# A change to a kernel

A Trainium2 kernel in raw Bass. Each change is traced through the code before it is run; then its result is given, and at the end why.

## The inputs

From the reference program:

~~~python
kernel_name = 'mk_pixart_resid_d1_seqx_r2_bda9a6'
~~~

The reference program's inputs, by name, type and shape:

~~~text
x: float32 [4, 1024, 512]
cond_1024: float32 [4, 512]
ctx_1024: float32 [4, 1024, 512]
L0_xcond_q_mu: float32 [1, 1, 512]
L0_xcond_q_logsig: float32 [1, 1, 512]
L0_xcond_lnkv_g: float32 [512]
L0_xcond_lnkv_b: float32 [512]
L0_xcond_lnq_g: float32 [512]
L0_xcond_lnq_b: float32 [512]
L0_xcond_lnm_g: float32 [512]
L0_xcond_lnm_b: float32 [512]
L0_xcond_lnp_g: float32 [512]
L0_xcond_lnp_b: float32 [512]
L0_xcond_wk: float32 [512, 512]
L0_xcond_bk: float32 [512]
L0_xcond_wv: float32 [512, 512]
L0_xcond_bv: float32 [512]
L0_xcond_wq: float32 [512, 512]
L0_xcond_bq: float32 [512]
L0_xcond_wu: float32 [512, 512]
L0_xcond_bu: float32 [512]
L0_xcond_w1: float32 [512, 512]
L0_xcond_b1: float32 [512]
L0_xcond_w2: float32 [512, 512]
L0_xcond_b2: float32 [512]
L0_ffn_w_router: float32 [512]
L0_ffn_W_qkv: float32 [1536, 512]
L0_ffn_W_out: float32 [512, 512]
L0_ffn_g1: float32 [512]
L0_ffn_g2: float32 [512]
L0_ffn_W1: float32 [1365, 512]
L0_ffn_W2: float32 [1365, 512]
L0_ffn_W3: float32 [512, 1365]
~~~

## The kernel

This version passes the check below. Parts that the changes do not touch are left out, as marked.

~~~python
import concourse.bass as bass
from concourse import mybir
import numpy as np
B, S, D, P = 4, 1024, 512, 128
C = D // P
NT = S // P
ROUNDS = 3
EPS_ATTN = 1e-8
LN_EPS = 1e-5
RMS_EPS = 1e-6
LOGIT_SCALE = 1.0 / (D ** -0.5)
CAP = 256
QT = CAP // P
H, HD = 16, 32
DFF = 1365
FC = -(-DFF // P)
HALF = B * CAP // 2
HT = HALF // P
AHEAD = 4
RING = 4
SKIP = 1.0e6
NEG = -1.0e30
# ... lines 23 to 32 left out
def build(nc, a):
    sems = {}
    def sem(name):
        if name not in sems:
            sems[name] = nc.alloc_semaphore(name)
        return sems[name]
# ... lines 39 to 45 left out
    score_d = scratch("score_d", [B, S])
    x1_d = scratch("x1_d", [B * S, D])
    tok_d = scratch("tok_d", [B * CAP, 1], i32)
    kT_d = scratch("kT_d", [B, 2, P, C, S])
    v_d = scratch("v_d", [B, 2, P, NT, D])
    s0_d = scratch("s0_d", [B, S, D])
    w1 = [at("w1h", [P, C, D], 0, f32r), at("w1l", [P, C, D], 8 * KB, f32r)]
    w2 = [at("w2h", [P, C, D], 16 * KB, f32r), at("w2l", [P, C, D], 24 * KB, f32r)]
    kT = [at("kTh", [P, C, S], 32 * KB, f32r), at("kTl", [P, C, S], 48 * KB, f32r)]
    v = [at("vh", [P, NT, D], 64 * KB, f32r), at("vl", [P, NT, D], 80 * KB, f32r)]
    zT = [at("zTh", [P, C, S], 96 * KB, f32r), at("zTl", [P, C, S], 112 * KB, f32r)]
# ... lines 57 to 70 left out
    colacc = at("colacc", [P, S], OR + 14 * KB)
# ... lines 72 to 87 left out
    score_row = at("score_row", [P, S], 48 * KB)
    unread = at("unread", [P, S], 52 * KB)
# ... lines 90 to 106 left out
    score = small("score", [P, NT])
# ... lines 108 to 140 left out
    qk = at("qk", [P, 2, 8, CAP], 16 * KB)
    yy0 = at("yy0", [P, QT, D], 80 * KB)
    hn = at("hn", [P, QT, D], 84 * KB)
    hT = [at("hTh", [P, C, CAP], 88 * KB, f32r), at("hTl", [P, C, CAP], 92 * KB, f32r)]
    stg_l = at("stg_l", [P, NT, D], 96 * KB)
    yyr = at("yyr", [P, (B - 1) * QT, D], 112 * KB)
    prb = [at(f"prb{k}", [P, 2, 3 * P], 128 * KB + 3 * KB * k) for k in range(3)]
    prb.append(at("prb3", [P, 2, 3 * P], 198 * KB))
    pT = at("pT", [P, 2, 2, 3 * P], 137 * KB)
    oT = [at("oTh", [P, C, CAP], 144 * KB, f32r), at("oTl", [P, C, CAP], 148 * KB, f32r)]
# ... lines 151 to 154 left out
    last_row = at("last_row", [P, S], 164 * KB)
    place = [at("place0", [P, 4, CAP], 164 * KB, f32r), at("place1", [P, 4, CAP], OR + 6 * KB, f32r)]
    places = at("places", [P, CAP], 185 * KB)
# ... lines 158 to 168 left out
    mask = at("mask", [P, 3 * P], 188 * KB)
    h2T = [at("h2Th", [P, C, B * CAP], 168 * KB, f32r), at("h2Tl", [P, C, B * CAP], 96 * KB, f32r)]
# ... lines 171 to 181 left out
    def bank(i):
        return ps[:, i, :]
# ... lines 184 to 190 left out
    ALL = slice(None)
    def cut(j, n=P):
        return slice(j * n, (j + 1) * n)
    QS = 1.0 / (HD ** 0.5)
    SAMPLE = ROUNDS * NT
    ALL_TILES = B * SAMPLE
    SPLITS = NT + 2
    SUMS = NT + 1
    EARLY = 6
    PARTS = (slice(0, EARLY), slice(EARLY, NT))
    def split_step(j, part=None):
# ... lines 202 to 214 stand in the diff
    QE = (0, 4, 1, 5, 2, 6, 3, 7)
    UNIT_BANK = {x: 5 + (k + 1 if k < 2 else k - 1) % 3 for k, x in enumerate(UNITS)}
    UNIT_BANK.update({("O", B - 1, 0): 5, ("O", B - 1, 1): 6})
    UNIT_BANK.update({("N", q, t): (7, 4)[t] for q in (B - 2, B - 1) for t in range(QT)})
    N_AFTER = {4: B - 2, 6: B - 1}
    def unit_read(x):
        kind, q, k = x
        if kind == "S":
            return "score_ready", B * NT + 1
        if kind == "I":
            return "idx_ready", B * 2
        name, n = {"T": ("h_split", QT), "Q": ("qk_read", 8), "V": ("vq_read", QT), "O": ("y_ready", QT),
                   "N": ("hf_ready", QT)}[kind]
        return name, q * n + k + 1
    def unit_before(x):
        k = UNITS.index(x)
# ... lines 231 to 251 left out
    def routed_sp(sp):
# ... lines 253 to 256 left out
        sp.wait_ge(sem("vq_done"), B * QT)
        sp.wait_ge(sem("qk_done"), B * 8)
# ... lines 259 to 269 left out
    def routed_pe_units(pe):
# ... lines 271 to 274 left out
        def bank_free(x):
            if unit_before(x):
                pe.wait_ge(sem(unit_read(unit_before(x))[0]), unit_read(unit_before(x))[1])
        def T(q, t):
# ... lines 279 to 303 stand in the diff
            nc.tensor.transpose(bank(UNIT_BANK["S", B - 1, 0])[0:NT, 0:P], score[:, :], ident[:, :])\
                .then_inc(sem("colsum_done"), 1)
        def I():
            bank_free(("I", B - 1, 0))
            pe.wait_ge(sem("counted"), (B - 1) * (3 * NT + 2) + 3 * NT + 1 + NT)
            pe.wait_ge(sem("consts"), 4 + 2 * C + 1)
            out = bank(UNIT_BANK["I", B - 1, 0])
            for t in range(QT):
                for j in range(NT):
# ... lines 313 to 330 stand in the diff
            else:
# ... lines 332 to 358 stand in the diff
                for k in range(3):
                    last = nc.tensor.transpose(bank(2 + g)[:, cut(k)], prb[n % 4][:, g, cut(k)], ident[:, :])
            last.then_inc(sem("turned"), 1)
        def values(c):
            q, e = divmod(c, EB)
            pe.wait_ge(sem("pT_ready"), 2 * c + 2)
# ... lines 365 to 368 left out
            for k in range(2):
                for h in range(4):
                    p_ = pT[:, h // 2, h % 2, :]
                    out = bank(4)[32 * h:32 * h + HD, :]
                    cs = cut(4 * e + h, HD)
                    if k == 0:
                        nc.tensor.matmul(out[:, 0:CAP], vt[q % 2][:, 0, cs], p_[:, 0:CAP], start=True, stop=False)
                    else:
                        last = nc.tensor.matmul(out[:, P:CAP], vt[q % 2][:, 1, cs], p_[:, CAP:], start=False, stop=True)
            last.then_inc(sem("o_done"), 2)
        def up(m, k, cs=range(C)):
            if k == 0 and cs[0] == 0:
                pe.wait_ge(sem("fw_split"), 3 * m + 2)
                if m >= 2:
                    pe.wait_ge(sem("gu_ready"), m - 1)
            if (m, k) == (0, 0):
                pe.wait_ge(sem("h2_split"), 2 * QT)
            if cs[0] == 0 and (m == 0 or (m, k) == (1, 0)):
                x = last_unit(up_banks(m)[k])
                pe.wait_ge(sem(unit_read(x)[0]), unit_read(x)[1])
            if (m, k) == (1, 1):
                pe.wait_ge(sem("o_split"), B * EB)
            if m == 2:
                pe.wait_ge(sem("y_ready"), TL + k + 1)
            if m - 1 in N_AFTER and k == 0:
                pe.wait_ge(sem("hf_ready"), (N_AFTER[m - 1] + 1) * QT)
            w = (u1, u2)[k]
# ... lines 396 to 402 stand in the diff
            pe.wait_ge(sem("fw_split"), 3 * (m + 1))
            pe.wait_ge(sem("gu_split"), m + 1)
            if ch == 0 and h:
                pe.wait_ge(sem("fo_ready"), HT)
            if m == 0:
                pe.wait_ge(sem("masked_ready"), PAIRS)
                pe.wait_ge(sem("pT_ready"), PAIRS)
            for t in range(HT):
                last = mm3(pe, bank(t), pair(guT, ALL, m % 2, cut(t)), pair(u3, ALL, m % RING, ALL),
                           ch == 0, ch == FC - 1)
                if ch == FC - 1:
# ... lines 414 to 448 stand in the diff
                if i == 1:
                    Q(2, 7)
# ... lines 451 to 509 stand in the diff
        down(0)
        up(1, 1)
        O(3, 0); O(3, 1)
        down(1)
        up(2, 0); up(2, 1)
        for m in range(3, CHUNKS):
            if m == FC:
                pe.wait_ge(sem("h2_split"), B * QT)
            up(m, 0); up(m, 1)
            if m in N_AFTER:
                N(N_AFTER[m], 0); N(N_AFTER[m], 1)
            down(m - 1)
        down(CHUNKS - 1)
    def routed_act_early(act, normalize):
        A = nc.scalar
        def queries_hi():
            act.wait_ge(sem("qw_in"), 3 * 16)
            act.wait_ge(sem("upd_done"), ALL_TILES)
# ... lines 528 to 535 left out
        def norm_gathered(q):
            act.wait_ge(sem("nm_g"), 4 * q + 4)
            for t in range(QT):
                tt = q * QT + t
                normalize("g", yrow(tt), yrow(tt), tt).then_inc(sem("xg_normed"), 1)
        def norm_rows(q):
            act.wait_ge(sem("rq_ready"), 4 * q + 4)
            for t in range(QT):
                tt = q * QT + t
                act.wait_ge(sem("xg_normed"), tt + 1)
                A.activation(hn[:, t, :], yrow(tt), ACT.Copy, scale=rq[:, tt % 4, 0:1]).then_inc(sem("hn_ready"), 1)
        def h_hi(q, t):
            act.wait_ge(sem("tr_h"), q * QT + t + 1)
            A.activation(hT[0][:, :, cut(t)], bank(UNIT_BANK["T", q, t]).rearrange("p (c n) -> p c n", c=C), ACT.Copy)\
                .then_inc(sem("h_hi"), 1)
        return queries_hi, values_hi, norm_gathered, norm_rows, h_hi
    def chunk_done(engine, m):
        h, ch = divmod(m, FC)
# ... lines 554 to 557 left out
    def routed_act(act, normalize, norm_gathered, norm_rows, h_hi):
        A = nc.scalar
        def qk_out(q, u):
            act.wait_ge(sem("qk_done"), q * 8 + u + 1)
            A.activation(qk[:, q % 2, QE[u], :], bank(UNIT_BANK["Q", q, u])[:, 0:CAP], ACT.Copy).then_inc(sem("qk_read"), 1)
        def v_out(q, t):
            act.wait_ge(sem("vq_done"), q * QT + t + 1)
            A.activation(vt[q % 2][:, t, :], bank(UNIT_BANK["V", q, t]), ACT.Copy).then_inc(sem("vq_read"), 1)
        def exps(n):
            act.wait_ge(sem("masked_ready"), n + 1)
            i = n % HP
            for g in range(2):
                h = 2 * i + g
                for t, cs in enumerate((slice(0, P), slice(P, 3 * P))):
                    A.activation(prb[n % 4][:, g, cs], prb[n % 4][:, g, cs], ACT.Exp, bias=nmax[:, h, t:t + 1], scale=-1.0,
                                 accum_out=psums[:, h, t:t + 1]).then_inc(sem("pexp_ready"), 1)
        def keep(n):
# ... lines 575 to 577 left out
            A.activation(pT[:, n % 2, :, :], ps[:, 2:4, 0:3 * P], ACT.Copy).then_inc(sem("pT_ready"), 1)
        def o_hi(c):
            q, e = divmod(c, EB)
            act.wait_ge(sem("o_done"), 2 * c + 2)
            if q:
                act.wait_ge(sem("proj_done"), q * QT)
            A.activation(oT[0][:, e, :], bank(4)[:, 0:CAP], ACT.Copy).then_inc(sem("o_hi"), 1)
# ... lines 585 to 593 left out
        def split_hi(m):
            r = m % RING
            act.wait_ge(sem(f"fw_in{r}"), (m // RING + 1) * 3 * 16)
            if m >= RING:
                chunk_done(act, m - RING)
            A.activation(u1[0][:, r, :, :], wst1[:, r, :, :], ACT.Copy).then_inc(sem("fw_hi"), 1)
            A.activation(u2[0][:, r, :, :], wst2[:, r, :, :], ACT.Copy).then_inc(sem("fw_hi"), 1)
            A.activation(u3[0][:, r, :], wst3[:, r, :], ACT.Copy).then_inc(sem("fw_hi"), 1)
# ... lines 602 to 604 left out
        def gate_hi(m):
            r = m % 2
            act.wait_ge(sem("gu_ready"), m + 1)
# ... lines 608 to 614 left out
                    act.wait_ge(sem("ssf_ready"), q * QT + t)
                A.activation(sqj[:, :], yrow(q * QT + t), ACT.Square, accum_out=ssq[:, 4 + t:5 + t])\
                    .then_inc(sem("ssf_ready"), 1)
# ... lines 618 to 706 stand in the diff
                if i == 1:
# ... lines 708 to 713 stand in the diff
                    qk_out(3, 3)
# ... lines 715 to 720 stand in the diff
                    again_hi(1)
                if i == 3:
                    split_hi(1)
                if i == 5:
                    silu(0)
                if i == 6:
                    gate_hi(0)
        split_hi(2)
        o_hi(B * EB - 1)
        silu(1); gate_hi(1)
        split_hi(3)
        act.wait_ge(sem("tr_h2"), 2 * QT)
        norm_again(2)
        split_hi(RING)
        for m in range(2, CHUNKS):
# ... lines 736 to 738 left out
            if m + RING - 1 < CHUNKS:
                split_hi(m + RING - 1)
            if m == 4:
                act.wait_ge(sem("tr_h2"), TL)
                norm_again(3)
    def routed_dve_early(dve, stats):
        V = nc.vector
# ... lines 746 to 753 left out
        def h_lo(q, t):
            dve.wait_ge(sem("h_hi"), q * QT + t + 1)
            V.tensor_tensor(hT[1][:, :, cut(t)], bank(UNIT_BANK["T", q, t]).rearrange("p (c n) -> p c n", c=C),
                            hT[0][:, :, cut(t)].bitcast(f32), ALU.subtract).then_inc(sem("h_split"), 1)
        return queries_lo, gathered_stats, h_lo
    def routed_dve(dve, gathered_stats, h_lo, last_x1, scores, count_tokens, rank_tokens):
        V = nc.vector
        def invert(n):
            i = n % HP
            dve.wait_ge(sem("pexp_ready"), 4 * n + 4)
# ... lines 764 to 775 stand in the diff
            e = c % EB
            dve.wait_ge(sem("o_hi"), c + 1)
            V.tensor_tensor(oT[1][:, e, :], bank(4)[:, 0:CAP], oT[0][:, e, :].bitcast(f32), ALU.subtract)\
                .then_inc(sem("o_split"), 1)
        def add_row(q, t):
            dve.wait_ge(sem("proj_done"), q * QT + t + 1)
            V.tensor_tensor(yrow(q * QT + t), bank(UNIT_BANK["O", q, t]), yrow(q * QT + t), ALU.add)\
                .then_inc(sem("y_ready"), 1)
        def squares(q):
            for t in range(QT):
# ... lines 786 to 788 left out
                elif q:
# ... lines 790 to 792 left out
        def scale_turned(q, t):
            dve.wait_ge(sem("tr_h2"), q * QT + t + 1)
            V.tensor_tensor(hf[:, t, :, :], bank(UNIT_BANK["N", q, t]).rearrange("p (c n) -> p c n", c=C),
# ... lines 796 to 811 left out
        def gate(m):
            r = m % 2
            dve.wait_ge(sem("sil_ready"), m + 1)
            V.tensor_tensor(gu[:, r, :], sil[:, r, :], bank(up_banks(m)[1]), ALU.mult).then_inc(sem("gu_ready"), 1)
# ... lines 816 to 828 left out
        def score(j):
            scores(B - 1, j, tbuf[:, 0, :])
        def wo_lo(c):
            dve.wait_ge(sem("w_hi"), 2 + 2 * C + 1)
            V.tensor_tensor(wo[1][:, c, :], wo_st[:, c, :], wo[0][:, c, :].bitcast(f32), ALU.subtract)\
# ... lines 834 to 849 stand in the diff
            dve.wait_ge(sem("counted"), n)
            for j in range(NT):
                V.tensor_scalar(place[j // 4][:, j % 4, :], places[:, :], rank[:, j:j + 1], None, ALU.is_equal)\
                    .then_inc(sem("counted"), 1)
        def chosen_tokens():
            dve.wait_ge(sem("colsum_done"), B * ROUNDS + 2)
            V.tensor_scalar(tokg[:, cut(B - 1, QT)],
                            bank(UNIT_BANK["I", B - 1, 0])[:, 0:2 * QT].rearrange("p (t o) -> p t o", o=2)[:, :, 0],
                            float((B - 1) * S), None, ALU.add).then_inc(sem("idx_ready"), 2)
        for n in range(PAIRS):
            q, i = divmod(n, HP)
            if (q, i) == (2, 1):
# ... lines 862 to 886 stand in the diff
                    score(6); score(7)
            if q == 1:
# ... lines 889 to 924 left out
            if q == 3:
# ... lines 926 to 930 left out
                    split_lo(0)
                if i == 4:
                    split_lo(1)
                if i == 5:
                    gate(0)
        squares(2)
        split_lo(2)
        o_lo(B * EB - 1)
        gate(1)
        split_lo(3)
# ... lines 941 to 955 left out
    def routed_pool_early(pool):
        G = nc.gpsimd
        def gather(q):
            for t in range(QT):
                G.indirect_dma_start(out=yrow(q * QT + t), out_offset=None, in_=x1_d[0:min(q + 1, B) * S, :],
                                     in_offset=bass.IndirectOffsetOnAxis(ap=tokg[:, q * QT + t:q * QT + t + 1], axis=0),
                                     bounds_check=min(q + 1, B) * S - 1, oob_is_err=False)\
# ... lines 963 to 972 left out
        def row_scale(q):
            rows_ = slice(q * QT, q * QT + QT)
            pool.wait_ge(sem("mv_g"), 2 * (q * QT + QT))
            rstd_two(mv["g"][:, rows_, :], rs["g"][:, rows_, :], "nm_g", 4 * q)
        def row_rms(q):
            rows_ = slice(q * QT, q * QT + QT)
            pool.wait_ge(sem("nm_g"), 4 * q + 2)
            r_ = rq[:, cut(q % 2, QT), :]
            G.tensor_tensor(r_[:, :, 1:2], mv["g"][:, rows_, 1:2], rs["g"][:, rows_, 0:1], ALU.mult)\
                .then_inc(sem("rq_ready"), 1)
            pool.wait_ge(sem("rq_ready"), 4 * q + 1)
            G.tensor_tensor(r_[:, :, 1:2], r_[:, :, 1:2], rs["g"][:, rows_, 0:1], ALU.mult).then_inc(sem("rq_ready"), 1)
# ... lines 985 to 989 left out
        def make_mask():
            pool.wait_ge(sem("cb_added"), ALL_TILES)
            G.memset(mask[:, :], 0.0).then_inc(sem("pool_step"), 1)
            pool.wait_ge(sem("pool_step"), 6)
            G.affine_select(out=mask[:, 0:P], in_=mask[:, 0:P], compare_op=ALU.is_ge, fill=NEG, base=0,
                            pattern=[[-1, P]], channel_multiplier=1).then_inc(sem("pool_step"), 1)
            G.affine_select(out=mask[:, P:3 * P], in_=mask[:, P:3 * P], compare_op=ALU.is_ge, fill=NEG, base=P,
                            pattern=[[-1, 2 * P]], channel_multiplier=1).then_inc(sem("pool_step"), 1)
        return gather, row_scale, row_rms, make_mask, rstd_two
    def routed_pool(pool, rstd_two, gather, row_scale, row_rms, base, scatter):
        G = nc.gpsimd
        def normalise(n):
            i = n % HP
            pool.wait_ge(sem("pinv_ready"), n + 1)
            for t, cs in enumerate((slice(0, P), slice(P, 3 * P))):
                p_ = prb[n % 4][:, :, cs]
                G.tensor_tensor(p_, p_, pinv[:, 2 * i:2 * i + 2, t:t + 1].to_broadcast([P, 2, cs.stop - cs.start]),
                                ALU.mult).then_inc(sem("prb_ready"), 1)
# ... lines 1008 to 1016 left out
        def final(k):
            n = (B - 1) * NT
            pool.wait_ge(sem("mv_f"), 2 * (n + 2 * k + 2))
# ... lines 1020 to 1026 stand in the diff
            if (q, i) == (2, 1):
                pool.wait_ge(sem("idx_ready"), B * 2)
                for k in range(2):
# ... lines 1030 to 1037 stand in the diff
                if i == 1:
                    scatter(B - 2, range(5, NT))
                    final(1)
# ... lines 1041 to 1048 left out
            if q == 1:
# ... lines 1050 to 1052 left out
                if i == 2:
                    pool.wait_ge(sem("slots_ready"), ALL_TILES)
                    G.iota(places[:, :], pattern=[[1, CAP]], base=0, channel_multiplier=0,
# ... lines 1056 to 1061 left out
        pool.wait_ge(sem("o_done"), PAIRS)
# ... lines 1063 to 1065 left out
        for t in range(B * QT):
            G.indirect_dma_start(out=x1g[:, t, :], out_offset=None, in_=x1_d,
                                 in_offset=bass.IndirectOffsetOnAxis(ap=tokg[:, t:t + 1], axis=0),
                                 bounds_check=B * S - 1, oob_is_err=False).then_inc(sem("xg_in1"), 16)
# ... lines 1070 to 1076 left out
        for t in range(B * QT):
            pool.wait_ge(sem("fo_ready"), t + 1)
            pool.nop(nofuse=True)
            G.indirect_dma_start(out=a["out"].rearrange("b s d -> (b s) d"),
                                 out_offset=bass.IndirectOffsetOnAxis(ap=tokg[:, t:t + 1], axis=0),
                                 in_=x1g[:, t, :], in_offset=None,
                                 bounds_check=B * S - 1, oob_is_err=False).then_inc(sem("final_out"), 16)
# ... lines 1084 to 1089 left out
    def z_scaled(n):
        r, j = divmod(n, NT)
# ... lines 1092 to 1100 left out
    with block:
        @block.sync
        def _(sp):
# ... lines 1104 to 1111 left out
            def load_weight(k, done, half=None):
                cs = slice(0, C) if half is None else cut(half, C // 2)
                sp.dma_start(wst[k][:, cs, :], a[k].rearrange("(c p) n -> p c n", p=P)[:, cs, :]).then_inc(sem(done), 16)
# ... lines 1115 to 1124 left out
            sp.dma_start(rows_d.rearrange("(o r) d -> o r d", o=1), pout[0:1, 0:3, :]).then_inc(sem("rows_out"), 16)
            sp.dma_start(cb_d.rearrange("(o b) d -> o b d", o=1), prow[0:1, 4:8, :]).then_inc(sem("rows_out"), 16)
            sp.dma_start(c0_d, c0out[0:1, 0:1]).then_inc(sem("rows_out"), 16)
            sp.wait_ge(sem("rows_out"), 3 * 16)
# ... lines 1129 to 1165 left out
            def finish_in(bb, t, k, g):
# ... lines 1167 to 1170 left out
                elif k == 1:
# ... lines 1172 to 1175 left out
                src = x1_d[bb * S + j * P:bb * S + (j + 1) * P, :]
# ... lines 1177 to 1185 left out
            def scores_out(bb):
# ... lines 1187 to 1189 left out
                else:
                    sp.wait_ge(sem("score_ready"), bb * NT + NT)
                    sp.dma_start(score_d[bb].rearrange("(j p) -> p j", p=P), score[:, :],
# ... lines 1193 to 1197 left out
            for g in range(B * ROUNDS):
                b, t = divmod(g, ROUNDS)
# ... lines 1200 to 1233 left out
                def result_out(k):
                    sp.wait_ge(sem("x1_ready"), b * NT + 4 * k + 4)
                    sp.dma_start(four(x1_d[b * S + k * 512:b * S + (k + 1) * 512, :]), stg[:, cut(k, 4), :])\
# ... lines 1237 to 1255 left out
            for k in range(2):
                sp.wait_ge(sem("x1_ready"), b * NT + 4 * k + 4)
                sp.dma_start(four(x1_d[b * S + k * 512:b * S + (k + 1) * 512, :]), stg_l[:, cut(k, 4), :])\
# ... lines 1259 to 1266 left out
        def _(pe):
            def fold(u):
                n, t = divmod(u, C)
# ... lines 1270 to 1318 left out
            def between(u):
# ... lines 1320 to 1330 left out
                elif u == 1:
                    fold(5)
                elif u == 2:
# ... lines 1334 to 1337 left out
                elif u == 3:
                    pe.wait_ge(sem("fold_step"), 3 * 8)
            for h in range(HS):
# ... lines 1341 to 1347 left out
                for u in range(8):
                    n = 8 * h + u
                    if n >= 6:
                        hb, ub = divmod(n - 6, 8)
# ... lines 1352 to 1369 left out
                    if u in turned:
                        i = turned.index(u)
                        if h == 1 and u == 1:
                            pe.wait_ge(sem("cols_step"), 6)
                        if h + 1 < HS:
# ... lines 1375 to 1381 stand in the diff
                yc = n8
                def logits(i, kh):
                    for c in range(C):
# ... lines 1385 to 1396 left out
                elif t == 0:
# ... lines 1398 to 1400 left out
                pe.wait_ge(sem("down_read"), n8 + AHEAD - 3)
                logits(1, 0)
                z_transpose(yc, 5)
                pe.wait_ge(sem("down_read"), n8 + AHEAD - 1)
# ... lines 1405 to 1412 left out
                pe.wait_ge(sem("down_read"), n8 + AHEAD)
# ... lines 1414 to 1440 left out
                def m_transpose(j):
# ... lines 1442 to 1444 left out
                    elif j == 1:
# ... lines 1446 to 1448 left out
                def hidden(h, f):
# ... lines 1450 to 1452 left out
                    if h == 1 and f >= 2:
                        pe.wait_ge(sem("down_read"), AHEAD + n8 + f - 1)
# ... lines 1455 to 1459 left out
                def down(j):
                    h = j // 4
                    if j in (4, 5):
                        pe.wait_ge(sem("down_read"), AHEAD + n8 + j - 1)
# ... lines 1464 to 1488 left out
                if last:
                    T(0, 0); T(0, 1)
                if not last:
                    z_transpose(yn, 2)
                down(6)
                if not last:
                    z_transpose(yn, 3)
# ... lines 1496 to 1502 stand in the diff
            for k in COLS:
                act.dma_start(cols[k][:, :], a[k]).then_inc(sem("cols_in"), 16)
            for i, k in enumerate(("gkv_row", "bu", "b2", "qls")):
# ... lines 1506 to 1613 left out
            def prob_split_hi(g, j, part=None):
# ... lines 1615 to 1618 left out
                ix = slice(0, NT) if part is None else PARTS[part]
# ... lines 1620 to 1625 left out
            queries_hi, values_hi, norm_gathered, norm_rows, h_hi = routed_act_early(act, normalize)
            def slot_round(g, last):
                n8 = g * NT
                b, t = divmod(g, ROUNDS)
# ... lines 1630 to 1655 left out
                def m_normalize(j):
# ... lines 1657 to 1659 left out
                    elif b:
# ... lines 1661 to 1691 left out
                if last:
# ... lines 1693 to 1695 left out
                    norm_gathered(0)
                    norm_rows(0)
                    h_hi(0, 0); h_hi(0, 1)
# ... lines 1699 to 1717 left out
            routed_act(act, normalize, norm_gathered, norm_rows, h_hi)
        @block.vector
        def _(dve):
# ... lines 1721 to 1725 left out
            V.memset(mx[:, :], 0.0).then_inc(sem("down_read"), AHEAD)
# ... lines 1727 to 1750 left out
            def fold(u):
                n, t = divmod(u, C)
# ... lines 1753 to 1921 left out
            def count_tokens(b, j, row, junk_, junk_eq):
                s_j = score[:, j:j + 1]
# ... lines 1924 to 1930 left out
                V.tensor_scalar(junk_[:, j * P:S], row[:, j * P:S], s_j, None, ALU.is_gt, ALU.add,
# ... lines 1932 to 1934 left out
            def rank_tokens(b):
# ... lines 1936 to 1941 left out
                V.tensor_scalar(over[:, :], rank[:, :], float(CAP), SKIP, ALU.is_ge, ALU.mult)\
# ... lines 1943 to 1946 left out
                V.tensor_scalar(toki[:, :], tokf[:, :], float(b * S), None, ALU.add).then_inc(sem("idx_ready"), 1)
                V.scalar_tensor_tensor(idx[:, :], rank[:, :], float(b * CAP), over[:, :], ALU.add, ALU.add)\
                    .then_inc(sem("idx_ready"), 1)
            def last_x1(j):
                dve.wait_ge(sem(f"x_in{j // 4}"), (HS // 2 + B) * 16)
                dve.wait_ge(sem("slots_ready"), ALL_TILES - NT + j + 1)
                V.tensor_tensor(stg_l[:, j, :], stg_l[:, j, :], slots[:, j, :], ALU.add).then_inc(sem("x1_ready"), 1)
                final_stats(B - 1, j)
# ... lines 1955 to 1957 left out
            def scores(b, j, out):
                dve.wait_ge(sem("xn_ready"), b * NT + j + 1)
                if j:
                    dve.wait_ge(sem("score_ready"), b * NT + j)
                V.tensor_tensor_reduce(out=out, in0=slots[:, j, :], in1=wr_row[:, :], scale=1.0,
                                       scalar=0.0, op0=ALU.mult, op1=ALU.add, accum_out=score[:, j:j + 1])\
                    .then_inc(sem("score_ready"), 1)
            queries_lo, gathered_stats, h_lo = routed_dve_early(dve, lambda k, n, src: stats(k, n, n, src))
            def slot_round(g, last):
                n8 = g * NT
                b, t = divmod(g, ROUNDS)
                yc, yn = n8, n8 + NT
                zn = NT + n8
                def finishes(s):
                    if not b:
                        return
                    for k, at_, buffer in finishing(t):
# ... lines 1975 to 1983 left out
                        if s == at_ + 3:
                            dve.wait_ge(sem("base_ready"), n + 1)
                            V.tensor_tensor_reduce(out=fb[:, 1, :], in0=fb[:, 1, :], in1=wr_row[:, :], scale=1.0,
                                                   scalar=0.0, op0=ALU.mult, op1=ALU.add, accum_out=score[:, j:j + 1])\
# ... lines 1988 to 2000 left out
                def sum_tile(i):
# ... lines 2002 to 2004 left out
                    elif 1 < i < NT - 1:
# ... lines 2006 to 2013 left out
                def split_prob(j, part=None):
# ... lines 2015 to 2017 left out
                    elif part == 1:
# ... lines 2019 to 2021 left out
                    ix = slice(0, NT) if part is None else PARTS[part]
# ... lines 2023 to 2071 left out
                def residual(j):
# ... lines 2073 to 2079 left out
                    V.tensor_tensor(tbuf[:, j % 2, :], bank(DB[j]), slots[:, j, :], ALU.add).then_inc(sem("down_read"), 1)
                    dve.wait_ge(sem("down_read"), AHEAD + n8 + j + 1)
# ... lines 2082 to 2191 left out
            routed_dve(dve, gathered_stats, h_lo, last_x1, scores, count_tokens, rank_tokens)
        @block.gpsimd
        def _(pool):
# ... lines 2195 to 2259 left out
            def scatter(b, tiles=range(NT)):
                pool.wait_ge(sem("idx_ready"), b * 2 + 2)
                for j in tiles:
                    G.indirect_dma_start(out=tok_d, in_=toki[:, j:j + 1], in_offset=None,
                                         out_offset=bass.IndirectOffsetOnAxis(ap=idx[:, j:j + 1], axis=0),
                                         bounds_check=B * CAP - 1, oob_is_err=False).then_inc(sem("scattered"), 16)
            def slot_round(g, last):
# ... lines 2267 to 2321 left out
                if last:
                    make_mask()
                    pool.wait_ge(sem("tok_in0"), 16)
                    pool.wait_ge(sem("upd_done"), ALL_TILES)
# ... lines 2326 to 2428 left out
~~~

## The check

Each version is built for the chip and then run in the instruction-level simulator with its race detector on. The run must end, and the outputs must be finite and agree with the reference within bounds. A version can fail by a data race, a semaphore race, a deadlock, NaN or inf, wrong values, a read of memory that it has not written, or a refusal by the build. The simulator fills memory that was never written with NaN and refuses most reads of bytes that still belong to an earlier tile.

## Change 1, to the kernel above

~~~diff
--- before.py
+++ after.py
@@ -202,13 +202,14 @@
         return j + 3 if part is None else 2 * part + j + 1
     HP = H // 2
     PAIRS = B * HP
+    QUADS = PAIRS // 2
     TL = (B - 1) * QT
     EB = H // 4
     CHUNKS = 2 * FC
     UNITS = ([("T", 0, 0), ("T", 0, 1)] + [("Q", 0, u) for u in range(8)] + [("V", 0, 0), ("V", 0, 1)]
              + [("T", 1, 0), ("T", 1, 1)] + [("Q", 1, u) for u in range(5)] + [("V", 1, 0), ("V", 1, 1)]
              + [("Q", 1, u) for u in range(5, 8)]
-             + [("T", 2, 0), ("T", 2, 1), ("S", B - 1, 0), ("Q", 2, 0), ("O", 0, 0), ("O", 0, 1)] + [("Q", 2, u) for u in range(1, 6)]
+             + [("T", 2, 0), ("T", 2, 1), ("Q", 2, 0), ("S", B - 1, 0), ("O", 0, 0), ("O", 0, 1)] + [("Q", 2, u) for u in range(1, 6)]
              + [("V", 2, 0), ("V", 2, 1), ("Q", 2, 6), ("I", B - 1, 0), ("Q", 2, 7), ("N", 0, 0), ("N", 0, 1), ("O", 1, 0), ("O", 1, 1)]
              + [("T", 3, 0), ("T", 3, 1)] + [("Q", 3, u) for u in range(4)] + [("V", 3, 0), ("V", 3, 1)]
              + [("Q", 3, u) for u in range(4, 8)] + [("N", 1, 0), ("N", 1, 1), ("O", 2, 0), ("O", 2, 1)])
@@ -279,25 +280,30 @@
             bank_free(("T", q, t))
             pe.wait_ge(sem("hn_ready"), q * QT + t + 1)
             tr(hn[:, t, :], bank(UNIT_BANK["T", q, t])).then_inc(sem("tr_h"), 1)
-        def Q(q, u):
-            bank_free(("Q", q, u))
+        FRONT, BACK = range(0, C // 2), range(C // 2, C)
+        def Q(q, u, cs=range(C)):
+            if cs[0] == 0:
+                bank_free(("Q", q, u))
             if u == 0:
                 pe.wait_ge(sem("h_split"), q * QT + QT)
                 pe.wait_ge(sem("w_split"), 2 + C)
             if q == 0 and u == 2:
                 pe.wait_ge(sem("down_read"), AHEAD + ALL_TILES - 2)
-            for c in range(C):
+            for c in cs:
                 last = mm3(pe, bank(UNIT_BANK["Q", q, u])[:, 0:CAP], pair(wqk, ALL, c, cut(QE[u])), pair(hT, ALL, c, ALL),
                            c == 0, c == C - 1)
-            last.then_inc(sem("qk_done"), 1)
-        def V(q, t):
-            bank_free(("V", q, t))
-            for c in range(C):
+            if cs[-1] == C - 1:
+                last.then_inc(sem("qk_done"), 1)
+        def V(q, t, cs=range(C)):
+            if cs[0] == 0:
+                bank_free(("V", q, t))
+            for c in cs:
                 if (q, t) == (0, 0):
                     pe.wait_ge(sem("w_split"), 2 + C + c + 1)
                 last = mm3(pe, bank(UNIT_BANK["V", q, t]), pair(hT, ALL, c, cut(t)), pair(wv, ALL, c, ALL),
                            c == 0, c == C - 1)
-            last.then_inc(sem("vq_done"), 1)
+            if cs[-1] == C - 1:
+                last.then_inc(sem("vq_done"), 1)
         def S():
             bank_free(("S", B - 1, 0))
             pe.wait_ge(sem("score_ready"), B * NT)
@@ -313,18 +319,19 @@
                     last = nc.tensor.matmul(out[:, cut(t, 2)], place[j // 4][:, j % 4, cut(t)], tokr[:, j, :],
                                             start=(j == 0), stop=(j == NT - 1))
             last.then_inc(sem("colsum_done"), 1)
-        def O(q, t):
-            if q < B - 1:
+        def O(q, t, cs=range(C)):
+            if q == B - 1:
+                pe.wait_ge(sem("gu_ready"), 1)
+            elif cs[0] == 0:
                 bank_free(("O", q, t))
-            else:
-                pe.wait_ge(sem("gu_ready"), 1)
             pe.wait_ge(sem("o_split"), q * EB + EB)
-            for c in range(C):
+            for c in cs:
                 if (q, t) == (0, 0):
                     pe.wait_ge(sem("w_split"), 2 + 2 * C + c + 1)
                 last = mm3(pe, bank(UNIT_BANK["O", q, t]), pair(oT, ALL, c, cut(t)), pair(wo, ALL, c, ALL),
                            c == 0, c == C - 1)
-            last.then_inc(sem("proj_done"), 1)
+            if cs[-1] == C - 1:
+                last.then_inc(sem("proj_done"), 1)
         def N(q, t):
             if q < B - 2:
                 bank_free(("N", q, t))
@@ -332,27 +339,29 @@
                 pe.wait_ge(sem("gu_ready"), {q_: m for m, q_ in N_AFTER.items()}[q])
             pe.wait_ge(sem("hn2_ready"), q * QT + t + 1)
             tr(hn[:, t, :], bank(UNIT_BANK["N", q, t])).then_inc(sem("tr_h2"), 1)
-        return T, Q, V, O, N, S, I
-    def routed_pe(pe, T, Q, V, O, N, S, I):
-        def scores(n):
-            q, i = divmod(n, HP)
-            if i % 2 == 0:
-                pe.wait_ge(sem("qk_read"), q * 8 + i + 2)
-            if n >= 1:
-                pe.wait_ge(sem("masked_ready"), n)
+        return T, Q, V, O, N, S, I, FRONT, BACK
+    def routed_pe(pe, T, Q, V, O, N, S, I, FRONT, BACK):
+        def scores(m):
+            q, e = divmod(m, EB)
+            pe.wait_ge(sem("qk_read"), q * 8 + 2 * e + 2)
+            if m == 0:
+                pe.wait_ge(sem("down_read"), AHEAD + ALL_TILES)
             else:
-                pe.wait_ge(sem("down_read"), AHEAD + ALL_TILES)
-            for g in range(2):
-                h = 2 * i + g
-                r, e = 32 * (h % 4), h // 4
-                rows_ = slice(r, r + HD)
-                nc.tensor.matmul(bank(g)[:, 0:P], qk[rows_, q % 2, e, 0:P], qk[rows_, q % 2, 4 + e, 0:P],
+                pe.wait_ge(sem("masked_ready"), 2 * m)
+            if m >= 2:
+                pe.wait_ge(sem("pT_ready"), 2 * m - 2)
+            for h in range(4):
+                rows_ = slice(32 * h, 32 * h + HD)
+                nc.tensor.matmul(bank(h)[:, 0:P], qk[rows_, q % 2, e, 0:P], qk[rows_, q % 2, 4 + e, 0:P],
                                  start=True, stop=True)
-                last = nc.tensor.matmul(bank(g)[:, P:3 * P], qk[rows_, q % 2, e, P:CAP], qk[rows_, q % 2, 4 + e, :],
+            for h in range(4):
+                rows_ = slice(32 * h, 32 * h + HD)
+                last = nc.tensor.matmul(bank(h)[:, P:3 * P], qk[rows_, q % 2, e, P:CAP], qk[rows_, q % 2, 4 + e, :],
                                         start=True, stop=True)
-            last.then_inc(sem("att_done"), 1)
+            last.then_inc(sem("att_done"), 4)
         def turn(n):
             pe.wait_ge(sem("prb_ready"), 2 * n + 2)
+            pe.wait_ge(sem("masked_ready"), min(2 * (n // 2) + 4, PAIRS))
             if n >= 1:
                 pe.wait_ge(sem("pT_ready"), n)
             for g in range(2):
@@ -396,7 +405,7 @@
             for c in cs:
                 last = mm3(pe, bank(up_banks(m)[k]), pair(w, ALL, m % RING, c, ALL),
                            pair(h2T, ALL, c, cut(m // FC, HALF)), c == 0, c == C - 1)
-            if k == 1:
+            if k == 1 and cs[-1] == C - 1:
                 last.then_inc(sem("up_done"), 1)
         def down(m):
             h, ch = divmod(m, FC)
@@ -414,35 +423,50 @@
                     last.then_inc(sem("ff_tile"), 1)
                 elif t == HT - 1:
                     last.then_inc(sem("ff_done"), 1)
-        Q(0, 0); Q(0, 1); Q(0, 2); Q(0, 3); Q(0, 4)
+        for u in range(5):
+            Q(0, u)
         scores(0)
-        Q(0, 5); Q(0, 6)
-        scores(1)
-        Q(0, 7)
-        scores(2)
-        V(0, 0); V(0, 1)
+        for u in range(5, 8):
+            Q(0, u)
+        V(0, 0)
+        V(0, 1, FRONT)
         for n in range(PAIRS):
             q, i = divmod(n, HP)
-            if n + 3 < PAIRS:
-                scores(n + 3)
-            if q < 2 and i == 0:
-                T(q + 1, 0)
+            if n % 2 == 0 and n // 2 + 1 < QUADS:
+                scores(n // 2 + 1)
             if q == 0:
-                if i in (2, 3):
-                    Q(1, 2 * i - 3)
-                if i in (4, 5):
-                    V(1, i - 4)
+                if i == 0:
+                    V(0, 1, BACK)
+                    T(1, 0); T(1, 1)
+                if i == 2:
+                    Q(1, 1)
+                if i == 3:
+                    Q(1, 3)
+                if i == 4:
+                    V(1, 0)
+                if i == 5:
+                    V(1, 1, FRONT)
                 if i == 6:
                     Q(1, 5)
                 if i == 7:
                     Q(1, 6)
             if q == 1:
+                if i == 0:
+                    T(2, 0); T(2, 1)
+                if i == 1:
+                    Q(2, 0, FRONT)
                 if i == 2:
                     O(0, 0)
-                if i in (3, 4, 5):
-                    Q(2, 2 * i - 5)
-                if i in (6, 7):
-                    V(2, i - 6)
+                if i == 3:
+                    O(0, 1)
+                if i == 4:
+                    Q(2, 2)
+                if i == 5:
+                    Q(2, 4)
+                if i == 6:
+                    V(2, 0)
+                if i == 7:
+                    V(2, 1, FRONT)
             if q == 2:
                 if i == 0:
                     Q(2, 6)
@@ -451,59 +475,81 @@
                 if i == 2:
                     O(1, 0)
                 if i == 3:
-                    O(1, 1)
+                    O(1, 1, FRONT)
                 if i == 4:
                     T(3, 0); T(3, 1)
                 if i == 5:
                     Q(3, 2)
-                if i in (6, 7):
-                    V(3, i - 6)
+                if i == 6:
+                    V(3, 0)
+                if i == 7:
+                    V(3, 1, FRONT)
             if q == 3:
-                if i < 2:
-                    Q(3, 2 * i + 4)
+                if i == 0:
+                    Q(3, 4)
+                if i == 1:
+                    Q(3, 6)
                 if i == 2:
                     O(2, 0)
-                if i in (4, 5):
-                    up(0, i - 4)
+                if i == 3:
+                    O(2, 1, FRONT)
+                if i == 4:
+                    up(0, 0)
+                if i == 5:
+                    up(0, 1, FRONT)
                 if i == 6:
                     up(1, 0, range(0, 2))
                 if i == 7:
                     up(1, 0, range(2, 3))
             if n >= 2 and n % 2 == 0:
                 values(n // 2 - 1)
+            if (q, i) == (0, 2):
+                Q(1, 2)
+            if (q, i) == (1, 4):
+                Q(2, 3)
+            if (q, i) == (3, 0):
+                Q(3, 5)
             turn(n)
-            if q < 2 and i == 0:
-                T(q + 1, 1)
-            if q == 1 and i == 0:
-                S()
-            if q < 2 and i == 1:
-                Q(q + 1, 0)
             if q == 0:
-                if i in (2, 3):
-                    Q(1, 2 * i - 2)
+                if i == 1:
+                    Q(1, 0)
+                if i == 3:
+                    Q(1, 4)
+                if i == 5:
+                    V(1, 1, BACK)
                 if i == 7:
                     Q(1, 7)
             if q == 1:
-                if i == 2:
-                    O(0, 1)
-                if i in (3, 4):
-                    Q(2, 2 * i - 4)
+                if i == 1:
+                    Q(2, 0, BACK)
+                    S()
+                if i == 3:
+                    Q(2, 1)
+                if i == 5:
+                    Q(2, 5)
+                if i == 7:
+                    V(2, 1, BACK)
             if q == 2:
                 if i == 0:
                     I()
                 if i == 1:
                     N(0, 0); N(0, 1)
+                if i == 3:
+                    O(1, 1, BACK)
                 if i == 4:
                     Q(3, 0); Q(3, 1)
                 if i == 5:
                     Q(3, 3)
+                if i == 7:
+                    V(3, 1, BACK)
             if q == 3:
-                if i < 2:
-                    Q(3, 2 * i + 5)
                 if i == 1:
+                    Q(3, 7)
                     N(1, 0); N(1, 1)
-                if i == 2:
-                    O(2, 1)
+                if i == 3:
+                    O(2, 1, BACK)
+                if i == 5:
+                    up(0, 1, BACK)
                 if i == 7:
                     up(1, 0, range(3, C))
         values(B * EB - 1)
@@ -618,89 +664,94 @@
         def final_norm(j):
             act.wait_ge(sem("nm_f"), 3 * (B - 1) * NT + 4 * (j // 2) + 4)
             normalize("f", slots[:, j, :], stg_l[:, j, :], j).then_inc(sem("xn_ready"), 1)
-        for u in range(5):
+        for u in range(8):
             qk_out(0, u)
-        qk_out(0, 5); qk_out(0, 6)
+        norm_gathered(1)
         exps(0)
-        qk_out(0, 7)
-        exps(1)
-        norm_gathered(1)
         act.wait_ge(sem("tr_h"), QT)
         norm_rows(1)
         v_out(0, 0)
-        exps(2)
+        exps(1)
         v_out(0, 1)
         for n in range(PAIRS):
             q, i = divmod(n, HP)
+            even = n % 2 == 0
+            if not even and n + 2 < PAIRS:
+                exps(n + 2)
             if q < 2 and i == 0:
-                h_hi(q + 1, 0)
+                h_hi(q + 1, 0); h_hi(q + 1, 1)
             if q == 0:
-                if i in (2, 3):
-                    qk_out(1, 2 * i - 3)
-                if i in (4, 5):
-                    v_out(1, i - 4)
+                if i == 2:
+                    qk_out(1, 1)
+                if i == 3:
+                    qk_out(1, 3)
+                if i == 4:
+                    v_out(1, 0)
                 if i == 6:
                     qk_out(1, 5)
                 if i == 7:
                     qk_out(1, 6)
             if q == 1:
-                if i in (3, 4, 5):
-                    qk_out(2, 2 * i - 5)
-                if i in (6, 7):
-                    v_out(2, i - 6)
+                if i == 4:
+                    qk_out(2, 2)
+                if i == 5:
+                    qk_out(2, 4)
+                if i == 6:
+                    v_out(2, 0)
             if q == 2:
                 if i < 2:
                     qk_out(2, 6 + i)
+                if i == 2:
+                    norm_gathered(3)
                 if i == 4:
                     h_hi(3, 0); h_hi(3, 1)
                 if i == 5:
                     qk_out(3, 2)
-                if i in (6, 7):
-                    v_out(3, i - 6)
+                if i == 6:
+                    v_out(3, 0)
             if q == 3:
                 if i < 2:
                     qk_out(3, 2 * i + 4)
-            rows_out = q and i == 2 or q == 2 and i == 3
-            if q == 2 and i == 2:
-                norm_gathered(3)
-            if rows_out:
-                exps(n + 3)
-            if q == 3 and i == 2:
-                act.wait_ge(sem("att_done"), TL // QT * HP)
-                split_hi(0)
+                if i == 2:
+                    act.wait_ge(sem("att_done"), TL // QT * HP * 2)
+                    split_hi(0)
+            if even and n + 2 < PAIRS:
+                exps(n + 2)
+            if even and n >= 2:
+                o_hi(n // 2 - 1)
+            if (q, i) == (0, 2):
+                qk_out(1, 2)
+            if (q, i) == (1, 4):
+                qk_out(2, 3)
+            if (q, i) == (3, 0):
+                qk_out(3, 5)
             keep(n)
-            if q == 3 and i == 0:
-                qk_out(3, 5)
-            if n >= 2 and n % 2 == 0:
-                o_hi(n // 2 - 1)
-            if q < 2 and i == 0:
-                h_hi(q + 1, 1)
-            if q == 2 and i == 2:
-                act.wait_ge(sem("tr_h2"), QT)
-                norm_rows(3)
-            if n + 3 < PAIRS and not rows_out:
-                exps(n + 3)
-            if q < 2 and i == 1:
-                qk_out(q + 1, 0)
             if q == 0:
-                if i in (2, 3):
-                    qk_out(1, 2 * i - 2)
-                if i == 7:
-                    qk_out(1, 7)
+                if i == 1:
+                    qk_out(1, 0)
+                if i == 3:
+                    qk_out(1, 4)
                 if i == 5:
+                    v_out(1, 1)
                     norm_gathered(2)
                 if i == 6:
                     act.wait_ge(sem("tr_h"), 2 * QT)
                     norm_rows(2)
-                if i in (2, 3, 4, 7):
-                    k = (2, 3, 4, 7).index(i)
-                    final_norm(2 * k); final_norm(2 * k + 1)
+                if i == 7:
+                    qk_out(1, 7)
+                if 1 <= i <= 4:
+                    final_norm(2 * i - 2); final_norm(2 * i - 1)
             if q == 1:
-                if i in (3, 4):
-                    qk_out(2, 2 * i - 4)
+                if i == 1:
+                    qk_out(2, 0)
+                if i == 3:
+                    qk_out(2, 1)
+                if i == 5:
+                    qk_out(2, 5)
                 if i == 6:
                     row_squares(0)
                 if i == 7:
+                    v_out(2, 1)
                     act.wait_ge(sem("tr_h"), 3 * QT)
                     norm_again(0)
             if q == 2:
@@ -708,6 +759,9 @@
                     act.wait_ge(sem("base_ready"), B * NT)
                     act.wait_ge(sem("score_ready"), B * NT)
                     again_hi(0)
+                if i == 2:
+                    act.wait_ge(sem("tr_h2"), QT)
+                    norm_rows(3)
                 if i == 4:
                     qk_out(3, 0); qk_out(3, 1)
                 if i == 5:
@@ -715,6 +769,8 @@
                 if i == 6:
                     act.wait_ge(sem("tr_h"), 4 * QT)
                     norm_again(1)
+                if i == 7:
+                    v_out(3, 1)
             if q == 3:
                 if i == 1:
                     qk_out(3, 7)
@@ -764,12 +820,12 @@
             V.reciprocal(pinv[:, 2 * i:2 * i + 2, :], psums[:, 2 * i:2 * i + 2, :]).then_inc(sem("pinv_ready"), 1)
         def masked_max(n):
             i = n % HP
-            dve.wait_ge(sem("att_done"), n + 1)
+            dve.wait_ge(sem("att_done"), 4 * (n // 2 + 1))
             if n >= 4:
                 dve.wait_ge(sem("turned"), n - 3)
             for g in range(2):
                 for t, cs in enumerate((slice(0, P), slice(P, 3 * P))):
-                    last = V.tensor_tensor_reduce(prb[n % 4][:, g, cs], bank(g)[:, cs], mask[:, cs], -QS, -NEG,
+                    last = V.tensor_tensor_reduce(prb[n % 4][:, g, cs], bank(2 * (n % 2) + g)[:, cs], mask[:, cs], -QS, -NEG,
                                                   ALU.add, ALU.min, nmax[:, 2 * i + g, t:t + 1])
             last.then_inc(sem("masked_ready"), 1)
         def o_lo(c):
@@ -834,16 +890,14 @@
                 .then_inc(sem("w_split"), 1)
         dve.wait_ge(sem("pool_step"), 4 + 4)
         gathered_stats(1)
-        masked_max(0)
-        masked_max(1)
         for c in range(C):
             dve.wait_ge(sem("w_hi"), 2 + C + c + 1)
             V.scalar_tensor_tensor(wv[1][:, c, :], wv_st[:, c, :], g1c[:, c:c + 1], wv[0][:, c, :].bitcast(f32),
                                    ALU.mult, ALU.subtract).then_inc(sem("w_split"), 1)
+        masked_max(0)
+        masked_max(1)
+        last_x1(0); last_x1(1)
         invert(0)
-        masked_max(2)
-        invert(1)
-        last_x1(0); last_x1(1)
         def place_tokens():
             n = (B - 1) * (3 * NT + 2) + 3 * NT + 1
             dve.wait_ge(sem("pool_step"), 4 + 4 + 1)
@@ -862,25 +916,26 @@
                 chosen_tokens()
             if (q, i) == (3, 3):
                 add_row(2, 1)
-            if n + 3 < PAIRS:
+            if n % 2 == 0 and n + 3 < PAIRS:
+                masked_max(n + 2)
                 masked_max(n + 3)
-            if n + 2 < PAIRS:
-                invert(n + 2)
+            if n + 1 < PAIRS:
+                invert(n + 1)
             if n >= 3 and n % 2 == 1:
                 o_lo(n // 2 - 1)
             if q < 2 and i == 0:
                 h_lo(q + 1, 0); h_lo(q + 1, 1)
-            if q == 1 and i == 0:
+            if q == 1 and i == 1:
                 dve.wait_ge(sem("colsum_done"), B * ROUNDS + 1)
                 V.tensor_copy(score_t[:, :], bank(UNIT_BANK["S", B - 1, 0])[0:NT, 0:P]).then_inc(sem("score_ready"), 1)
             if q == 0:
                 if i in (1, 2, 3):
                     last_x1(2 * i); last_x1(2 * i + 1)
                 if i == 4:
-                    score(0); score(1); score(2)
+                    score(0); score(1)
                 if i == 5:
                     gathered_stats(2)
-                    score(3)
+                    score(2); score(3)
                 if i == 6:
                     score(4); score(5)
                 if i == 7:
@@ -1020,7 +1075,6 @@
             rstd_two(mv["f"][:, cut(k, 2), :], rs["f"][:, cut(k, 2), :], "nm_f", 3 * n + 4 * k)
         row_scale(1); row_rms(1)
         normalise(0)
-        normalise(1)
         final(0)
         for n in range(PAIRS):
             q, i = divmod(n, HP)
@@ -1030,8 +1084,8 @@
                     pool.wait_ge(sem(f"x1_out{k}"), B * 16)
                 pool.nop(nofuse=True)
                 gather(3)
-            if n + 2 < PAIRS:
-                normalise(n + 2)
+            if n + 1 < PAIRS:
+                normalise(n + 1)
             if q == 0:
                 if i == 0:
                     scatter(B - 2, range(2, 5))
@@ -1375,7 +1429,7 @@
                             c_transpose(h + 1, i)
                     if h + 1 == HS and 3 <= u < 7:
                         z_transpose(0, u - 3)
-            T, Q, V, O, N, S, I = routed_pe_units(pe)
+            T, Q, V, O, N, S, I, FRONT, BACK = routed_pe_units(pe)
             def slot_round(g, last):
                 n8 = g * NT
                 b, t = divmod(g, ROUNDS)
@@ -1496,7 +1550,7 @@
                 down(7)
             for g in range(B * ROUNDS):
                 slot_round(g, g == B * ROUNDS - 1)
-            routed_pe(pe, T, Q, V, O, N, S, I)
+            routed_pe(pe, T, Q, V, O, N, S, I, FRONT, BACK)
         @block.scalar
         def _(act):
             A = nc.scalar
~~~

### Trace

1. Hunks in diff order.
- `QUADS = PAIRS // 2` = 16. In `UNITS`, `("S", 3, 0)` and `("Q", 2, 0)` swap, which swaps their banks, 6 and 7.
- `Q`, `V` and `O` take `cs`. `qk_done`, `vq_done` and `proj_done` are incremented only by the part that holds c = 3.
- PE `scores(m)` covers four heads in banks 0 to 3, with `att_done` += 4. `turn` gains a `masked_ready` wait. `up_done` comes only with the last part.
- The PE loop is re-ordered, and halves sit on either side of `turn(n)`.
- The ACT loop is re-ordered: `exps(n + 2)`, `o_hi` before `keep(n)`, `final_norm` at i = 1..4, and the `split_hi(0)` wait on `att_done` is doubled.
- DVE: `masked_max` reads bank `2 * (n % 2) + g`, two pairs per even n. `invert(n + 1)` replaces `invert(n + 2)`. The `score_t` copy moves to n = 9.
- Pool: `normalise(n + 1)`. FRONT and BACK are passed through.

2. Unit order. Is the issue order on PE still that of `UNITS`?
- n = 0: V(0,1) back half, T(1,0), T(1,1). n = 1..7: Q(1,0) to Q(1,4), V(1,0), V(1,1), Q(1,5) to Q(1,7).
- n = 8: T(2,0), T(2,1). n = 9: Q(2,0), S. Then O(0,0), O(0,1), Q(2,1) to Q(2,5), V(2,0), V(2,1), Q(2,6), I, Q(2,7), N, N, O(1,0), O(1,1).
- This matches the new list. S has index 27, bank 5 + 26 % 3 = 7. T(2,0) has index 24 and also bank 7. The reader of T(2,0) is `h_lo(2, 0)` at DVE n = 8, before S at PE n = 9. The order holds.

3. Banks 2 and 3 now hold scores and turned probabilities. Can `scores(m)` overwrite a turned tile that is still unread?
- It is issued at n = 2m - 2 and waits for `pT_ready` >= 2m - 2 = n, so `keep(n - 1)` has read banks 2 and 3. It also waits for `masked_ready` >= 2m, so the previous quad is read.
- Middle trip, n = 8: `scores(5)` waits for `masked_ready` 10 and `pT_ready` 8. `turn(8)` then waits for min(12, 32) = 12, that is pairs 10 and 11, the quad just written.
- Last trip, n = 28: `scores(15)` is issued and `turn(28)` waits for 32.
- The four row groups write four different banks, so the row-tile collision which the Trainium skill's PSUM page describes is not met. Each bank's two `start=True` writes cover disjoint columns and accumulate nothing, so clearing the bits loses nothing. Closed by the two waits.

4. `qk_read` counts. `scores(m)` needs q*8 + 2e + 2.
- `scores(4)` at n = 6 needs 10, and Q(1,1) was issued at n = 2. `scores(8)` at n = 14 needs 18, and Q(2,1) came at n = 11. `scores(15)` at n = 28 needs 32, and Q(3,7) came at n = 25. No shortage.
- For `split_hi(0)`, 3 * 8 * 2 = 48 = 12 quads of 4, which is the old meaning of 24 pairs.

5. `prb` has four slots. `masked_max(5)` at DVE n = 2 waits for `turned` >= 2, and `turn(1)` was issued at PE n = 1. `masked_max(29)` at n = 26 waits for 26, which is `turn(25)`. Both are satisfied before the PE needs them.

6. First trips, searched for a cycle.
- Before the loop, ACT `v_out(0, 1)` waits for the back half at PE n = 0. That follows `scores(1)`, which needs `masked_ready` 2 from DVE `masked_max(1)`. That in turn needs only `att_done` 4.
- `turn(0)` needs `masked_ready` 4 (DVE n = 0) and `prb_ready` 2 from `normalise(0)`, which depends on `invert(0)` and `exps(0)`.
- `keep(0)` follows `turn(0)`. No cycle appears.
- Some Pool lines with the later `final(k)` calls are left out, so their order against `final_norm` is not judged.

7. `o_hi` now stands in front of `keep`. ACT issues `if even and n >= 2: o_hi(n // 2 - 1)` and then `keep(n)`. Inside `o_hi(c)`, `if q: act.wait_ge(sem("proj_done"), q * QT)` protects `oT`. Does each needed projection finish without `keep(n)`?
- q = 1: c = 4 at n = 10 waits for `proj_done` >= 2, from O(0,1). On PE, `values(4)` and `turn(10)` come at n = 10, then the whole of O(0,1) at n = 11 before `turn(11)`. O(0,1) needs `o_split` 4 (`o_lo(3)`, DVE n = 9) and `qk_read` 17 (ACT n = 9). Neither depends on `keep(10)`, so this trip goes through.

8. q = 2: c = 8 at n = 18 waits for `proj_done` >= 2 * 2 = 4. The fourth increment is that of O(1,1).
- At q = 2, i = 3 (n = 19) the PE issues `O(1, 1, FRONT)`, then `turn(n)`, and only afterwards `O(1, 1, BACK)`.
- FRONT is `range(0, 2)`, so `if cs[-1] == C - 1` is false for it. It gives no increment, and `proj_done` stays at 3.
- `turn(19)` contains `pe.wait_ge(sem("pT_ready"), n)`, here 19. Each `keep` adds 1, so 19 requires `keep(18)`.
- `keep(18)` comes after `o_hi(8)` on ACT. ACT's queue is strict FIFO by the Trainium skill's TensorE page, and the wait stands in front of it in ACT's stream.
- The cycle is: ACT at `o_hi(8)` wants `proj_done` 4; the PE's BACK half stands behind `turn(19)`; `turn(19)` wants `pT_ready` 19; `keep(18)` stands behind `o_hi(8)`.

9. Can anything else break the cycle?
- `proj_done` is incremented only in `O`, and `pT_ready` only in `keep`. The PE's reordering pulls weight loads ahead, but matmuls keep program order, so BACK's increment cannot pass the transposes of `turn(19)`.
- Before the change `keep(n)` preceded `o_hi`, and O(1,1) was issued whole before `turn(19)`. That explains why the same wait was harmless.
- The same shape returns at q = 3: `o_hi(12)` at n = 26 wants 6, while the back half of O(2,1) stands behind `turn(27)`, which wants `pT_ready` 27.

10. Weighing. Steps 2 to 5 close on printed waits, and step 6 finds no earlier stall in what is shown. The cycle of step 8 involves no timing: it is met on every schedule at pairs 18 and 19. Nothing printed suggests a data race before it. The forecast is that ACT and PE stop for ever there, with the other engines held up behind them.

Verdict before the run: it deadlocks (chance of passing: 3 in 100).

### Result

The version deadlocked.

~~~text
DeadlockException: Deadlock detected!
simulate(): machine quiescent with 36 timeline(s) still parked — deadlock:
  core 0 I-12170: parked on SemWait { wait: SyncWait { sync_type: semaphore, id: 191, ant_name: Some("pT_ready"), wait_mode: sem_ge_imm, wait_value: Some(19), wait_reg: None }, receive_overhead_ns: 29 }
  core 0 I-16234: parked on SemWait { wait: SyncWait { sync_type: semaphore, id: 194, ant_name: Some("proj_done"), wait_mode: sem_ge_imm, wait_value: Some(4), wait_reg: None }, receive_overhead_ns: 8 }
  core 0 I-22171: parked on SemWait { wait: SyncWait { sync_type: semaphore, id: 232, ant_name: Some("o_hi"), wait_mode: sem_ge_imm, wait_value: Some(9), wait_reg: None }, receive_overhead_ns: 7 }
~~~

## Trying a fix

Step 8 found this fault. The `pT_ready` 19 line is `turn(19)` on the PE, the `proj_done` 4 line is `o_hi(8)` on ACT, and the `o_hi` 9 line is DVE's `o_lo(8)`, a victim. Moving `keep(n)` ahead of `o_hi` cuts both this cycle and its twin at pair 26, and the split halves remain.

~~~diff
--- before.py
+++ after.py
@@ -718,6 +718,4 @@
             if even and n + 2 < PAIRS:
                 exps(n + 2)
-            if even and n >= 2:
-                o_hi(n // 2 - 1)
             if (q, i) == (0, 2):
                 qk_out(1, 2)
@@ -727,4 +725,6 @@
                 qk_out(3, 5)
             keep(n)
+            if even and n >= 2:
+                o_hi(n // 2 - 1)
             if q == 0:
                 if i == 1:
~~~

`keep(18)` now supplies `pT_ready` 19. `turn(19)` also needs `exps(19)` from ACT at n = 17 and `masked_max(21)` from DVE at n = 18, both ahead of the stall, so the back half can give `proj_done` 4. Pair 26 closes likewise: `exps(27)` and `masked_max(29)` precede it. No count or buffer changes. The remaining risk is a fault after pair 18, in the tail or in left-out lines, which the first run never reached. Chance of passing: 80 in 100.

The patched version passed the check.

The run confirms that with `keep(n)` first the loop gets past pairs 18 and 26 and the check ends clean; the patched version was not run on a chip. The patch cures the fault. It gives up one part of the change, `o_hi` ahead of `keep(n)` on even pairs, and keeps the split halves. The code shows another place: the back halves of O(1,1) and O(2,1) before `turn(19)` and `turn(27)`, untried.

## Why change 1 failed

The rule comes from the code: a wait must not precede, in its own stream, the increment on which the awaited work depends. Before the change two things kept it: `keep(n)` stood ahead of `o_hi`, and O(1, 1) was issued whole ahead of its `turn`.

A chip would hang too: by the Trainium skill's TensorE page ACT is strict FIFO and matmuls keep program order, so neither side can pass. Not run on a chip.

The trace in hindsight. Step 8 decided it and holds. Step 7's finding that q = 1 goes through is borne out, since the stall came at q = 2.

Step 9's second instance recounts correctly, but the failing run stopped before it. In the patched version `keep(26)` stands ahead of `o_hi(12)`, so that instance is gone too.

Step 6 left the order of the later `final(k)` calls open over left-out lines. The patched version moves only `o_hi` on ACT and passes, which settles that doubt for the simulator.

To carry over. When a matmul unit is split around another step and its increment moves to the second half, trace each wait on that increment: nothing queued behind the wait may be needed by the step in between. Do it for each q, since here q = 1 kept its unit whole while q = 2 and q = 3 did not.
